# Reordered start-up of the attention projections: input loads, first layer norm, ones-row memsets and first transposes across five engines

A Trainium2 kernel in raw Bass, reviewed for correctness before it was run.

## The reference

~~~python
import numpy as np
import jax
import jax.numpy as jnp
def _softmax(x, axis=-1):
    return jax.nn.softmax(x, axis=axis)
def _gelu(x):
    return jax.nn.gelu(x, approximate=True)
def _silu(x):
    return jax.nn.silu(x)
def _sigmoid(x):
    return jax.nn.sigmoid(x)
def _layernorm(x, axis=-1, eps=1e-05):
    m = jnp.mean(x, axis=axis, keepdims=True)
    v = jnp.var(x, axis=axis, keepdims=True)
    return (x - m) / jnp.sqrt(v + eps)
def _scatter_add(tgt, idx, src, axis=0):
    return tgt.at[idx].add(src)
def _segment_sum(src, seg, n):
    return jax.ops.segment_sum(src, seg, n)
kernel_name = 'mk_flamingo_gated_d1_seqx_r4_0173ec'
def setup_inputs(seed: int=0):
    np.random.seed(seed)
    _w = jnp.asarray
    def _rec_inputs():
        import jax
        import jax.numpy as jnp
        _rk = jax.random.key(seed)
        x = 7.22e-05 + 1 * jax.random.normal(jax.random.fold_in(_rk, 1), (4, 512, 256), jnp.float32)
        _lenS = 512 - jax.random.randint(jax.random.fold_in(_rk, 7), (4,), 0, max(1, 512 // 4) + 1, jnp.int32)
        _lenS2 = 512 - jax.random.randint(jax.random.fold_in(_rk, 8), (4,), 0, max(1, 512 // 4) + 1, jnp.int32)
        _ctx_1024P = jax.random.normal(jax.random.fold_in(_rk, 11), (4, 16, 256), jnp.float32)
        _ctx_1024c = jax.random.dirichlet(jax.random.fold_in(_rk, 511), 0.3 * jnp.ones((16,), jnp.float32), (4, 512))
        _ctx_1024t = jnp.einsum('bsk,bkd->bsd', _ctx_1024c, _ctx_1024P)
        _ctx_1024t = _ctx_1024t * jax.lax.rsqrt(jnp.mean(jnp.square(_ctx_1024t)) + 1e-12) * 0.953939
        ctx_1024 = 4.13588e-05 + 0.999923 * (_ctx_1024t + 0.3 * jax.random.normal(jax.random.fold_in(_rk, 611), (4, 512, 256), jnp.float32))
        _g = jax.random.normal(jax.random.fold_in(_rk, 9001), (2, 1), jnp.float32)
        _g = jnp.sign(_g) * jnp.maximum(jnp.abs(_g), 1.0) + (_g == 0) * 1.0
        g_xattn = _g[0]
        g_ffn = _g[1]
        return (x, ctx_1024, g_xattn, g_ffn)
    x, ctx_1024, g_xattn, g_ffn = _rec_inputs()
    def _L0_xattn_setup():
        import jax, jax.numpy as jnp
        import numpy as np
        D_MODEL = 256
        NUM_HEADS = 16
        D_K = D_MODEL // NUM_HEADS
        def _split_heads(x):
            B, S, _ = x.shape
            return x.reshape(B, S, NUM_HEADS, D_K).transpose(0, 2, 1, 3)
        key = jax.random.key(seed)
        ks = jax.random.split(key, 11)
        B, S = (4, 512)
        s = 1.0 / np.sqrt(D_MODEL)
        return {'Q': jax.random.normal(ks[0], (B, S, D_MODEL), jnp.float32), 'K': jax.random.normal(ks[1], (B, S, D_MODEL), jnp.float32), 'V': jax.random.normal(ks[2], (B, S, D_MODEL), jnp.float32), 'Wq': jax.random.normal(ks[3], (D_MODEL, D_MODEL), jnp.float32) * s, 'bq': jax.random.normal(ks[4], (D_MODEL,), jnp.float32) * 0.01, 'Wk': jax.random.normal(ks[5], (D_MODEL, D_MODEL), jnp.float32) * s, 'bk': jax.random.normal(ks[6], (D_MODEL,), jnp.float32) * 0.01, 'Wv': jax.random.normal(ks[7], (D_MODEL, D_MODEL), jnp.float32) * s, 'bv': jax.random.normal(ks[8], (D_MODEL,), jnp.float32) * 0.01, 'Wo': jax.random.normal(ks[9], (D_MODEL, D_MODEL), jnp.float32) * s, 'bo': jax.random.normal(ks[10], (D_MODEL,), jnp.float32) * 0.01}
    _L0_xattn_all = _L0_xattn_setup()
    _L0_xattn_in = {k: v for k, v in _L0_xattn_all.items() if k in ('Wq', 'bq', 'Wk', 'bk', 'Wv', 'bv', 'Wo', 'bo')}
    del _L0_xattn_all
    def _L0_ffn_setup():
        import jax, jax.numpy as jnp
        import numpy as np
        E = 8
        TOPK = 2
        H = 256
        I = 256
        ISH = I * 2
        B, S = (2, 256)
        key = jax.random.key(seed)
        ks = jax.random.split(key, 7)
        s = 0.02
        return {'hidden_states': jax.random.normal(ks[0], (B, S, H), jnp.float32), 'w_router': jax.random.normal(ks[1], (H, E), jnp.float32) * s, 'fc1_w': jax.random.normal(ks[2], (E, H, 2 * I), jnp.float32) * s, 'fc2_w': jax.random.normal(ks[3], (E, I, H), jnp.float32) * s, 'gate_w': jax.random.normal(ks[4], (H, ISH), jnp.float32) * s, 'up_w': jax.random.normal(ks[5], (H, ISH), jnp.float32) * s, 'down_w': jax.random.normal(ks[6], (ISH, H), jnp.float32) * s}
    _L0_ffn_all = _L0_ffn_setup()
    _L0_ffn_in = {k: v for k, v in _L0_ffn_all.items() if k in ('w_router', 'fc1_w', 'fc2_w', 'gate_w', 'up_w', 'down_w')}
    del _L0_ffn_all
    return {'x': x, 'ctx_1024': ctx_1024, 'g_xattn': g_xattn, 'g_ffn': g_ffn, 'L0_xattn_Wq': _L0_xattn_in['Wq'], 'L0_xattn_bq': _L0_xattn_in['bq'], 'L0_xattn_Wk': _L0_xattn_in['Wk'], 'L0_xattn_bk': _L0_xattn_in['bk'], 'L0_xattn_Wv': _L0_xattn_in['Wv'], 'L0_xattn_bv': _L0_xattn_in['bv'], 'L0_xattn_Wo': _L0_xattn_in['Wo'], 'L0_xattn_bo': _L0_xattn_in['bo'], 'L0_ffn_w_router': _L0_ffn_in['w_router'], 'L0_ffn_fc1_w': _L0_ffn_in['fc1_w'], 'L0_ffn_fc2_w': _L0_ffn_in['fc2_w'], 'L0_ffn_gate_w': _L0_ffn_in['gate_w'], 'L0_ffn_up_w': _L0_ffn_in['up_w'], 'L0_ffn_down_w': _L0_ffn_in['down_w']}
def reference(x, ctx_1024, g_xattn, g_ffn, L0_xattn_Wq, L0_xattn_bq, L0_xattn_Wk, L0_xattn_bk, L0_xattn_Wv, L0_xattn_bv, L0_xattn_Wo, L0_xattn_bo, L0_ffn_w_router, L0_ffn_fc1_w, L0_ffn_fc2_w, L0_ffn_gate_w, L0_ffn_up_w, L0_ffn_down_w):
    import jax
    import jax.numpy as jnp
    def _L0_xattn_ref(Q, K, V, Wq, bq, Wk, bk, Wv, bv, Wo, bo):
        import jax, jax.numpy as jnp
        import numpy as np
        D_MODEL = 256
        NUM_HEADS = 16
        D_K = D_MODEL // NUM_HEADS
        def _split_heads(x):
            B, S, _ = x.shape
            return x.reshape(B, S, NUM_HEADS, D_K).transpose(0, 2, 1, 3)
        q = _split_heads(Q @ Wq.T + bq)
        k = _split_heads(K @ Wk.T + bk)
        v = _split_heads(V @ Wv.T + bv)
        scale = 1.0 / jnp.sqrt(jnp.asarray(D_K, jnp.float32))
        scores = jnp.einsum('bhqd,bhkd->bhqk', q, k) * scale
        attn = jax.nn.softmax(scores, axis=-1)
        ctx = jnp.einsum('bhqk,bhkd->bhqd', attn, v)
        B, H, S, Dk = ctx.shape
        ctx = ctx.transpose(0, 2, 1, 3).reshape(B, S, H * Dk)
        return ctx @ Wo.T + bo
    def _L0_ffn_ref(hidden_states, w_router, fc1_w, fc2_w, gate_w, up_w, down_w):
        import jax, jax.numpy as jnp
        import numpy as np
        E = 8
        TOPK = 2
        H = 256
        I = 256
        ISH = I * 2
        B, S = (2, 256)
        orig_shape = hidden_states.shape
        x = hidden_states.reshape(-1, orig_shape[-1])
        logits = x @ w_router
        top_logits, top_idx = jax.lax.top_k(logits, TOPK)
        scores = jax.nn.softmax(top_logits, axis=-1)
        flat_idx = top_idx.reshape(-1)
        sorted_idx = jnp.argsort(flat_idx)
        permuted = x[sorted_idx // TOPK]
        eid = flat_idx[sorted_idx]
        out_perm = jnp.zeros((permuted.shape[0], orig_shape[-1]), x.dtype)
        for e in range(E):
            m = (eid == e).astype(x.dtype)[:, None]
            h1 = permuted * m @ fc1_w[e]
            proj, gate = jnp.split(h1, 2, axis=-1)
            out_perm = out_perm + jax.nn.silu(proj) * gate @ fc2_w[e]
        unperm = jnp.zeros_like(out_perm).at[sorted_idx].set(out_perm)
        moe_out = (unperm.reshape(-1, TOPK, orig_shape[-1]) * scores[:, :, None]).sum(axis=1)
        moe_out = moe_out.reshape(orig_shape)
        shared = jax.nn.silu(hidden_states @ gate_w) * (hidden_states @ up_w) @ down_w
        return moe_out + shared
    x = x + jnp.tanh(g_xattn[0]) * _L0_xattn_ref(_layernorm(x, axis=-1), ctx_1024, ctx_1024, L0_xattn_Wq, L0_xattn_bq, L0_xattn_Wk, L0_xattn_bk, L0_xattn_Wv, L0_xattn_bv, L0_xattn_Wo, L0_xattn_bo)
    x = x + jnp.tanh(g_ffn[0]) * _L0_ffn_ref(_layernorm(x, axis=-1), L0_ffn_w_router, L0_ffn_fc1_w, L0_ffn_fc2_w, L0_ffn_gate_w, L0_ffn_up_w, L0_ffn_down_w)
    return x
_drawn_inputs = setup_inputs
def setup_inputs(seed=0):
    import zlib
    import numpy as np
    out = dict(_drawn_inputs(seed))
    spreads = {}
    factors = {'L0_xattn_bq': 8.0,
     'L0_xattn_bk': 8.0,
     'L0_xattn_bv': 8.0,
     'L0_xattn_bo': 7.774,
     'L0_ffn_w_router': 6.27,
     'L0_ffn_fc1_w': 5.414,
     'L0_ffn_fc2_w': 5.41,
     'L0_ffn_gate_w': 2.75,
     'L0_ffn_up_w': 2.721,
     'L0_ffn_down_w': 2.718}
    for name, (base, spread) in spreads.items():
        noise = np.random.default_rng([zlib.crc32(name.encode()), seed]).standard_normal(out[name].shape)
        drawn = base * np.exp(spread * noise) if base else spread * noise
        out[name] = jnp.asarray(drawn.astype(out[name].dtype))
    for name, factor in factors.items():
        out[name] = (out[name] * factor).astype(out[name].dtype)
    return out
~~~

## The kernel before

This version passed the check below.

Parts that the change does not touch are left out, as marked.

~~~python
from contextlib import ExitStack
import concourse.bass as bass
from concourse import mybir
P = 128
ALU = mybir.AluOpType
ACT = mybir.ActivationFunctionType
AX = mybir.AxisListType
F32 = mybir.dt.float32
BF16 = mybir.dt.bfloat16
U32 = mybir.dt.uint32
I32 = mybir.dt.int32
def flamingo_layer(nc, x, ctxT, g_xattn, g_ffn, WqT, bq, WkT, bk, WvT, bv, WoT, bo,
                   w_router, fc1_w, fc2_w, gate_w, up_w, down_w, out):
    B, S, D = x.shape
    H = 16
    DK = D // H
    T = B * S
    NT = T // P
    TB = S // P
    DC = D // P
    E = fc1_w.shape[0]
    I2 = fc1_w.shape[2]
    IE = I2 // 2
    ISH = gate_w.shape[1]
    IC = ISH // P
    G = 4
    NG = H // G
    GROUPS = B * NG
    TERMS = 6
    Q_PART = [0, 1, 2, 0, 1, 0]
    K_PART = [0, 0, 0, 1, 1, 2]
    KS = TERMS * DK
    KM = KS + 2
    VW = 2 * DK
    SLOTS = (2 * T + E * (P - 1)) // P
    UN = 3
    assert SLOTS % UN == 0
    PASSES = SLOTS // UN
    EPS = 1e-5
    q_scr = nc.dram_tensor("q_parts", (B, 3, D, S), BF16, kind="Internal").ap()
    k_scr = nc.dram_tensor("k_parts", (B, 3, D, S), BF16, kind="Internal").ap()
    v_scr = nc.dram_tensor("v_rows", (B, TB, P, H * VW), F32, kind="Internal").ap()
    slot_x = nc.dram_tensor("slot_x", (SLOTS * P, D), F32, kind="Internal").ap()
    slot_y = nc.dram_tensor("slot_y", (SLOTS * P, D), F32, kind="Internal").ap()
    with ExitStack() as stack:
        def sb(name, shape, dt=F32):
            return stack.enter_context(nc.sbuf_tensor(name, shape, dt))
        def sem(name):
            return stack.enter_context(nc.semaphore(name))
# ... lines 50 to 54 left out
        W = {n: sb(f"w_{n}", [P, DC, D]) for n in "qkvo"}
# ... lines 56 to 66 left out
        X = sb("X", [P, NT, D])
        CH = sb("CH", [P, NT, D])
        ZERO = sb("ZERO", [P, D])
# ... lines 70 to 78 left out
        PS = stack.enter_context(nc.psum_tensor("PS", [P, 8, 512], F32))
        fc1 = R3[:, :].rearrange("p (c e n) -> p c e n", c=DC, e=E)
        XN = R2[:, 0:2048].rearrange("p (s t d) -> p s t d", s=2, t=TB)
        XNT = R2[:, 2048:4096].rearrange("p (s c n) -> p s c n", s=2, c=DC)
        CT = R2[:, 4096:6144].rearrange("p (s c n) -> p s c n", s=2, c=DC)
        QF = R2[:, 6144:8192].rearrange("p (j n) -> p j n", j=4)
        VA = R3[:, 0:4096].rearrange("p (s t w) -> p s t w", s=2, t=TB)
        RQ = R3[:, 4096:5120].rearrange("p (j n) -> p j n", j=2)
        QP = R3[:, 5120:8192].bitcast(BF16).rearrange("p (j a n) -> p j a n", j=4, a=3)
        QS = [R1[:, 1024 * g:1024 * (g + 1)].bitcast(BF16).rearrange("p (h n) -> p h n", h=G) for g in range(NG)]
        KST = [R1[:, 4096 + 1024 * g:4096 + 1024 * (g + 1)].bitcast(BF16).rearrange("p (h n) -> p h n", h=G)
               for g in range(NG)]
        PT = R2[:, :].rearrange("p (k h n) -> p k h n", k=TB, h=G)
        VG = [R4[:, 512 * g:512 * (g + 1)].rearrange("p (k w) -> p k w", k=TB) for g in range(NG)]
        OT = [R4[:, 2048 + 512 * i:2048 + 512 * (i + 1)] for i in range(2)]
# ... lines 94 to 96 left out
        CTT = R2[:, 0:2048].rearrange("p (s c n) -> p s c n", s=2, c=DC)
        AO = R2[:, 2048:4096].rearrange("p (s n) -> p s n", s=4)
        H2T = R1[:, 0:4096].rearrange("p (c n) -> p c n", c=DC)
        SG = R2[:, 4096:5120].rearrange("p (s n) -> p s n", s=2)
        HS = R1[:, 4096:8192].rearrange("p (s c n) -> p s c n", s=2, c=IC)
        XG = R4[:, 0:768].rearrange("p (s d) -> p s d", s=UN)
        XGT = R4[:, 768:1536].rearrange("p (s d) -> p s d", s=UN)
        HE = R4[:, 1536:2304].rearrange("p (s d) -> p s d", s=UN)
        HET = R4[:, 2304:3072].rearrange("p (s d) -> p s d", s=UN)
        SE = R2[:, 5120:5888].rearrange("p (s d) -> p s d", s=UN)
        YE = R2[:, 5888:6656].rearrange("p (s d) -> p s d", s=UN)
        NGA = 8
        GA = R3[:, 0:2 * NGA * D].rearrange("p (s k d) -> p s k d", s=NGA, k=2)
        FO = R3[:, 4096:4096 + NGA * D].rearrange("p (s d) -> p s d", s=NGA)
        LG = sb("LG", [P, NT, E])
# ... lines 112 to 117 left out
        OH = sb("OH", [P, 3, NT, E])
        CU = sb("CU", [P, 2, NT, E])
# ... lines 120 to 129 left out
        w_in = {n: sem(f"w_in_{n}") for n in ("q", "k", "v", "o", "router", "shared", "fc1", "fc2", "small")}
        x_in = sems("x_in", B)
        ct_in = sems("ct_in", 2)
        const_ready, consts = sem("const_ready"), sem("consts")
        scaled = sem("scaled")
        ln_stats, ln_mv, ln_ve, ln_rstd = sem("ln_stats"), sem("ln_mv"), sem("ln_ve"), sem("ln_rstd")
        xn_ready, xt_done, xnt_ready = sem("xn_ready"), sem("xt_done"), sem("xnt_ready")
        qk_done, v_done = sem("qk_done"), sem("v_done")
        qf_ready, q1_ready, qr_ready, q2_ready, q3_ready = (sem(n) for n in ("qf_ready", "q1_ready", "qr_ready", "q2_ready", "q3_ready"))
        qp_out, va_out = sems("qp_out", 4), sems("va_out", 2)
        va_ready = sem("va_ready")
        va_ones = sem("va_ones")
        ld_group = sems("ld_group", NG)
        kones = sem("kones")
        smax_done, max_ready = sem("smax_done"), sem("max_ready")
        mt_done, m1_ready, m2_ready = sem("mt_done"), sem("m1_ready"), sem("m2_ready")
# ... lines 146 to 156 left out
        y_out = sems("y_out", UN)
        ga_in = sems("ga_in", 2 * NGA)
        fo1, fo_ready = sem("fo1"), sem("fo_ready")
        fo_out = sems("fo_out", NGA)
        block = stack.enter_context(nc.Block())
        def wait(eng, s, n):
            if not isinstance(n, int) or n > 0:
                eng.wait_ge(s, n)
        def over_slots(eng, step):
            for it in range(2):
                for u in range(UN):
                    step(it, u, it == 0, False)
            with eng.Fori(2, PASSES - 1) as it:
                for u in range(UN):
                    step(it, u, False, False)
            for u in range(UN):
                step(PASSES - 1, u, False, True)
        EARLY = 4 * G
        def smax_schedule(i, kt):
            s = 4 * i + 6 + kt
            return s if s < GROUPS * G else None
        OUT_AT = TB + 1
        M2_AT = 2 * TB + 2
        BE = B - 1
        COMBINED = (0, 1, 1, 2)
        AHEAD = 2
        ROUTE_DIFF = 2 * NT + 2
        ROUTE_OH = ROUTE_DIFF + 3
        ROUTE_POS = ROUTE_OH + 27
        ROUTE_EID = ROUTE_POS + 3
        @block.sync
        def _(sp):
            sp.dma_start(W["v"][:, :, :], WvT.rearrange("(c p) n -> p c n", p=P)).then_inc(w_in["v"], 16)
            sp.dma_start(W["k"][:, :, :], WkT.rearrange("(c p) n -> p c n", p=P)).then_inc(w_in["k"], 16)
            sp.dma_start(W["q"][:, :, :], WqT.rearrange("(c p) n -> p c n", p=P)).then_inc(w_in["q"], 16)
            sp.dma_start(CT[:, 1, :, :], ctxT[:, S:2 * S].rearrange("(c p) n -> p c n", p=P)).then_inc(ct_in[1], 16)
            for b in range(2, B):
                sp.dma_start(X[:, b * TB:(b + 1) * TB, :], x[b].rearrange("(t p) d -> p t d", p=P)).then_inc(x_in[b], 16)
            sp.dma_start(W["o"][:, :, :], WoT.rearrange("(c p) n -> p c n", p=P)).then_inc(w_in["o"], 16)
            def store_parts(b):
                sp.wait_ge(va_ready, TB * (b + 1))
                sp.dma_start(v_scr[b].rearrange("t p w -> p t w"), VA[:, b % 2, :, :]).then_inc(va_out[b % 2], 16)
                for j in range(4):
                    dst = k_scr if j < 2 else q_scr
                    sp.wait_ge(q1_ready, 4 * b + j + 1)
                    sp.wait_ge(q3_ready, 4 * b + j + 1)
                    sp.dma_start(dst[b, :, (j % 2) * P:(j % 2 + 1) * P, :].rearrange("a p n -> p a n"), QP[:, j, :, :])\
                      .then_inc(qp_out[j], 16)
            def parts_stored(b):
                for j in range(4):
                    sp.wait_ge(qp_out[j], 16 * (b + 1))
                sp.wait_ge(va_out[b % 2], 16 * (b // 2 + 1))
            def load_group(i):
                b, g = divmod(i, NG)
                if i >= NG:
                    sp.wait_ge(pv_done, TB * (i - NG + 1))
                rows = slice(g * G * DK, (g + 1) * G * DK)
                for t in range(TERMS):
                    sp.dma_start(QS[g][t * DK:(t + 1) * DK, :, :],
                                 q_scr[b, Q_PART[t], rows, :].rearrange("(h d) n -> d h n", h=G)).then_inc(ld_group[g], 16)
                    sp.dma_start(KST[g][t * DK:(t + 1) * DK, :, :],
                                 k_scr[b, K_PART[t], rows, :].rearrange("(h d) n -> d h n", h=G)).then_inc(ld_group[g], 16)
                sp.dma_start(VG[g][:, :, :], v_scr[b, :, :, g * G * VW:(g + 1) * G * VW].rearrange("t p w -> p t w"))\
                  .then_inc(ld_group[g], 16)
            def load_max(i):
                for part, s in ((0, m1_ready), (1, m2_ready)):
                    sp.wait_ge(s, i + 1)
                    sp.dma_start(QS[i % NG][KS + part:KS + part + 1, :, :].rearrange("p h n -> p (h n)"),
                                 mparts[:, i % 2, part, :]).then_inc(m_in[i % 2], 16)
            store_parts(0)
            parts_stored(0)
# ... lines 228 to 260 left out
            def slot_dmas(it, u, first, last):
                j = it * UN + u
                if not last:
                    sp.wait_ge(xg_t, j + 1)
                    sp.dma_start(XG[:, u, :], slot_x[bass.ds((j + UN) * P, P), :]).then_inc(xg_in[u], 16)
                if not (first and u == 0):
                    before_u = (u - 1) % UN
                    sp.wait_ge(y_ready, j)
                    sp.dma_start(slot_y[bass.ds((j - 1) * P, P), :], YE[:, before_u, :]).then_inc(y_out[before_u], 16)
            over_slots(sp, slot_dmas)
            sp.wait_ge(y_ready, SLOTS)
            sp.dma_start(slot_y[(SLOTS - 1) * P:SLOTS * P, :], YE[:, UN - 1, :]).then_inc(y_out[UN - 1], 16)
            for t in range(NT):
                b, q = divmod(t, TB)
                sp.wait_ge(fo_ready, t + 1)
                sp.dma_start(out[b, q * P:(q + 1) * P, :], FO[:, t % NGA, :]).then_inc(fo_out[t % NGA], 16)
            for n in range(NGA):
                sp.wait_ge(fo_out[n], 16 * (NT // NGA))
        @block.gpsimd
        def _(pool):
            nc.gpsimd.memset(ident[:, :], 0.0).then_inc(const_ready, 1)
            nc.gpsimd.memset(before[:, :], 1.0).then_inc(const_ready, 1)
            nc.gpsimd.memset(ones[:, :], 1.0).then_inc(consts, 1)
            nc.gpsimd.memset(minus_half[:, :], -0.5).then_inc(consts, 1)
            nc.gpsimd.memset(ZERO[:, :], 0.0).then_inc(zero_ready, 1)
            pool.wait_ge(const_ready, 2)
            nc.gpsimd.affine_select(out=ident[:, :], in_=ident[:, :], compare_op=ALU.not_equal, fill=1.0, base=0,
                                    pattern=[[-1, P]], channel_multiplier=1).then_inc(consts, 1)
            nc.gpsimd.affine_select(out=before[:, :], in_=before[:, :], compare_op=ALU.is_gt, fill=0.0, base=0,
                                    pattern=[[1, P]], channel_multiplier=-1).then_inc(consts, 1)
            nc.gpsimd.iota(io8[:, :], [[1, E]], base=0, channel_multiplier=0,
                           allow_small_or_imprecise_dtypes=True).then_inc(consts, 1)
            nc.gpsimd.iota(io16[:, :], [[P, NT]], base=0, channel_multiplier=0,
                           allow_small_or_imprecise_dtypes=True).then_inc(consts, 1)
            nc.gpsimd.iota(io40[:, :], [[1, SLOTS]], base=0, channel_multiplier=0,
                           allow_small_or_imprecise_dtypes=True).then_inc(consts, 1)
            nc.gpsimd.memset(VA[:, :, :, :], 1.0).then_inc(va_ones, 1)
            for g in range(NG):
                pool.wait_ge(kones, g) if g else pool.wait_ge(va_ones, 1)
                nc.gpsimd.memset(KST[g][KS:KM, :, :], 1.0).then_inc(kones, 1)
            pool.wait_ge(kones, NG)
            for b in range(B):
                pool.wait_ge(ln_ve, b + 1)
                sl = slice(b * TB, (b + 1) * TB)
                nc.gpsimd.tensor_tensor(rstd[:, sl], var_eps[:, sl], minus_half[:, sl], ALU.pow).then_inc(ln_rstd, 1)
            for b in range(B):
                pool.wait_ge(ln_ve, B + b + 1)
                sl = slice(b * TB, (b + 1) * TB)
                nc.gpsimd.tensor_tensor(rstd[:, sl], var_eps[:, sl], minus_half[:, sl], ALU.pow).then_inc(ln_rstd, 1)
            pool.wait_ge(dve_route, ROUTE_POS)
            pool.wait_ge(zero_out, 16)
            for t in range(NT):
                for k in range(2):
                    nc.gpsimd.indirect_dma_start(slot_x, bass.IndirectOffsetOnAxis(ap=pos[:, k, t:t + 1], axis=0),
                                                 CH[:, t, :], None).then_inc(scattered, 16)
            for u in range(UN):
                pool.wait_ge(y_out[u], 16 * (SLOTS // UN))
            for t in range(NT):
                for k in range(2):
                    if t >= NGA:
                        pool.wait_ge(fo_ready, t - NGA + 1)
                    nc.gpsimd.indirect_dma_start(GA[:, t % NGA, k, :], None, slot_y,
                                                 bass.IndirectOffsetOnAxis(ap=pos[:, k, t:t + 1], axis=0))\
                        .then_inc(ga_in[2 * (t % NGA) + k], 16)
        @block.scalar
        def _(act):
            act.dma_start(X[:, 0:TB, :], x[0].rearrange("(t p) d -> p t d", p=P)).then_inc(x_in[0], 16)
            act.dma_start(CT[:, 0, :, :], ctxT[:, 0:S].rearrange("(c p) n -> p c n", p=P)).then_inc(ct_in[0], 16)
            act.dma_start(X[:, TB:2 * TB, :], x[1].rearrange("(t p) d -> p t d", p=P)).then_inc(x_in[1], 16)
            for n, (t_, src) in enumerate(((bias_qk[:, 0, :], bq), (bias_qk[:, 1, :], bk))):
                act.dma_start(t_, src).then_inc(w_in["small"], 16)
            for t_, src in ((bv_row, bv), (bo_row, bo)):
                act.dma_start(t_[:, :], src.partition_broadcast(P)).then_inc(w_in["small"], 16)
            for n, src in enumerate((g_xattn, g_ffn)):
                act.dma_start(gates[:, n:n + 1], src.partition_broadcast(P)).then_inc(w_in["small"], 16)
            act.wait_ge(w_in["small"], 96)
            nc.scalar.activation(tg[:, :], gates[:, :], ACT.Tanh).then_inc(scaled, 1)
            nc.scalar.activation(bias_sc[:, 0, :], bias_qk[:, 0, :], ACT.Copy, scale=0.25).then_inc(scaled, 1)
            nc.scalar.activation(bias_sc[:, 1, :], bias_qk[:, 1, :], ACT.Copy).then_inc(scaled, 1)
            act.wait_ge(scaled, 3)
            def xnt_first(b):
                act.wait_ge(xt_done, 2 * b + 1)
                if b >= 2:
                    act.wait_ge(qk_done, 4 * (b - 1))
                nc.scalar.copy(XNT[:, b % 2, 0, :], PS[:, 0, :]).then_inc(xnt_ready, 1)
            xnt_first(0)
            for b in range(B):
                for j in range(4):
                    if j == 2 and b + 1 < B:
                        xnt_first(b + 1)
                    act.wait_ge(qk_done, 4 * b + j + 1)
                    if j == 1 and b + 2 < B:
                        act.wait_ge(v_done, 2 * (b + 1))
                        act.dma_start(CT[:, b % 2, :, :], ctxT[:, (b + 2) * S:(b + 3) * S]
                                      .rearrange("(c p) n -> p c n", p=P)).then_inc(ct_in[b % 2], 16)
                    if b:
                        act.wait_ge(qr_ready, 4 * (b - 1) + j + 1)
                    bias = bias_sc[:, 1 - j // 2, j % 2:j % 2 + 1]
                    scale = 1.0 if j < 2 else 0.25
                    nc.scalar.activation(QF[:, j, :], PS[:, 2 + j % 2, :], ACT.Identity, bias=bias, scale=scale).then_inc(qf_ready, 1)
                    if b:
                        act.wait_ge(qp_out[j], 16 * b)
                    nc.scalar.activation(QP[:, j, 0, :], PS[:, 2 + j % 2, :], ACT.Identity, bias=bias, scale=scale).then_inc(q1_ready, 1)
            def m_first(i):
                act.wait_ge(mt_done, i + 1)
                if i >= 2:
                    act.wait_ge(m_in[i % 2], 32 * (i // 2))
                nc.scalar.copy(mparts[:, i % 2, 0, :], PS[0:G * TB, 7, 0:P]).then_inc(m1_ready, 1)
            def out_copy(i):
                act.wait_ge(pv_done, TB * (i + 1))
                if i >= 2:
                    act.wait_ge(ot_t, i - 1)
                nc.scalar.copy(OT[i % 2], PS[:, 6, :]).then_inc(ot_ready, 1)
            for i in range(GROUPS):
                if i == 0:
                    m_first(0)
                for kt in range(TB):
                    for j in range(G):
                        act.wait_ge(st_done, G * (TB * i + kt) + j + 1)
                        if i:
                            act.wait_ge(pv_done, TB * (i - 1) + kt + 1)
                        nc.scalar.activation(PT[:, kt, j, :], PS[:, j, :], ACT.Exp).then_inc(exp_done, 1)
                        if j == 2 and kt == 0 and i:
                            out_copy(i - 1)
                        if j == 2 and kt == 2 and i + 1 < GROUPS:
                            m_first(i + 1)
            out_copy(GROUPS - 1)
# ... lines 388 to 417 left out
            def slot_acts(it, u, first, last):
# ... lines 419 to 422 left out
                nc.scalar.activation(SE[:, u, :], PS[:, 1 + u, 0:IE], ACT.Silu).then_inc(se_ready, 1)
                if not (last and u == UN - 1):
                    act.wait_ge(xg_t, j + 2)
                    nc.scalar.copy(XGT[:, (u + 1) % UN, :], PS[:, 0, 0:D]).then_inc(xgt_ready, 1)
                act.wait_ge(he_t, j + 1)
                nc.scalar.copy(HET[:, u, :], PS[:, 4, 0:IE]).then_inc(het_ready, 1)
            over_slots(act, slot_acts)
            for b in range(BE, B):
                for c in range(IC):
                    silu(b, c)
        @block.vector
        def _(dve):
            def layernorm(b, n0):
                sl = slice(b * TB, (b + 1) * TB)
                for t in range(TB):
                    nc.vector.bn_stats(stats[:, b * TB + t, :], X[:, b * TB + t, :]).then_inc(ln_stats, 1)
                dve.wait_ge(ln_stats, 4 * (n0 + b + 1))
                for t in range(TB):
                    nc.vector.bn_aggr(mv[:, b * TB + t, :], stats[:, b * TB + t, :]).then_inc(ln_mv, 1)
                dve.wait_ge(ln_mv, 4 * (n0 + b + 1))
                nc.vector.tensor_scalar(var_eps[:, sl], mv[:, sl, 1], EPS, None, ALU.add).then_inc(ln_ve, 1)
            def normalise(b, n0, dst, ready):
                dve.wait_ge(ln_rstd, n0 + b + 1)
                for t in range(TB):
                    tt = b * TB + t
                    nc.vector.tensor_scalar(dst(t), X[:, tt, :], mv[:, tt, 0:1], rstd[:, tt:tt + 1],
                                            ALU.subtract, ALU.mult).then_inc(ready, 1)
            def one_max(n):
                s, qt = divmod(n, TB)
                i, j = divmod(s, G)
                dve.wait_ge(smax_done, n + 1)
                if n % 16 == 0 and i >= 2:
                    dve.wait_ge(mt_done, i - 1)
                nc.vector.tensor_reduce(nmax[:, i % 2, j * TB + qt:j * TB + qt + 1], PS[:, 4 + n % 2, :], AX.X,
                                        ALU.max, negate=True).then_inc(max_ready, 1)
            early = iter(range(EARLY))
            def early_max(b):
                if b >= 2:
                    n = next(early, None)
                    if n is not None:
                        one_max(n)
            for b in range(2):
                dve.wait_ge(x_in[b], 16)
                layernorm(b, 0)
            normalise(0, 0, lambda t: XN[:, 0, t, :], xn_ready)
            dve.wait_ge(w_in["small"], 96)
            dve.wait_ge(va_ones, 1)
            dve.wait_ge(xt_done, 2)
            nc.vector.tensor_copy(XNT[:, 0, 1, :], PS[:, 1, :]).then_inc(xnt_ready, 1)
            for b in range(B):
                s = b % 2
                if b + 1 < B:
                    if b:
                        dve.wait_ge(xt_done, 2 * b)
                    normalise(b + 1, 0, lambda t: XN[:, (b + 1) % 2, t, :], xn_ready)
                if b >= 2:
                    dve.wait_ge(va_out[s], 16 * (b // 2))
                for t in range(TB):
                    dve.wait_ge(v_done, 2 * b + t // 2 + 1)
                    nc.vector.tensor_tensor(
                        VA[:, s, t, :].rearrange("p (h w) -> p h w", w=VW)[:, :, 0:DK],
                        PS[:, 6 + t // 2, (t % 2) * D:(t % 2 + 1) * D].rearrange("p (h w) -> p h w", w=DK),
                        bv_row[:, :].rearrange("p (h w) -> p h w", w=DK), ALU.add).then_inc(va_ready, 1)
                    early_max(b)
                for j in range(4):
                    n = 4 * b + j
                    dve.wait_ge(qf_ready, n + 1)
                    dve.wait_ge(q1_ready, n + 1)
                    if n >= 2:
                        dve.wait_ge(q3_ready, n - 1)
                    nc.vector.tensor_tensor(RQ[:, n % 2, :], QF[:, j, :], QP[:, j, 0, :], ALU.subtract).then_inc(qr_ready, 1)
                    dve.wait_ge(qr_ready, n + 1)
                    if b:
                        dve.wait_ge(qp_out[j], 16 * b)
                    nc.vector.tensor_copy(QP[:, j, 1, :], RQ[:, n % 2, :]).then_inc(q2_ready, 1)
                    early_max(b)
                    dve.wait_ge(q2_ready, n + 1)
                    nc.vector.tensor_tensor(QP[:, j, 2, :], RQ[:, n % 2, :], QP[:, j, 1, :], ALU.subtract).then_inc(q3_ready, 1)
                    if j == 1 and b + 1 < B:
                        dve.wait_ge(xt_done, 2 * b + 4)
                        if b >= 1:
                            dve.wait_ge(qk_done, 4 * b)
                        nc.vector.tensor_copy(XNT[:, (b + 1) % 2, 1, :], PS[:, 1, :]).then_inc(xnt_ready, 1)
                if b + 2 < B:
                    dve.wait_ge(x_in[b + 2], 16)
                    layernorm(b + 2, 0)
            def head_max(s):
                for qt in range(TB):
                    one_max(TB * s + qt)
            def m_second(i):
                dve.wait_ge(m1_ready, i + 1)
                nc.vector.tensor_tensor(mparts[:, i % 2, 1, :], PS[0:G * TB, 7, 0:P], mparts[:, i % 2, 0, :],
                                        ALU.subtract).then_inc(m2_ready, 1)
            def denominators(i):
                dve.wait_ge(ot_t, i + 1)
                if i >= 2:
                    dve.wait_ge(ctx_ready, TB * (i - 1))
                o = PS[:, 7, :].rearrange("p (q h w) -> p q h w", q=TB, h=G)
                nc.vector.reciprocal(rden[:, i % 2, :, :], o[:, :, :, DK]).then_inc(rden_ready, 1)
            def head_out(i, qt):
                b, g = divmod(i, NG)
                dve.wait_ge(rden_ready, i + 1)
                o = PS[:, 7, qt * P:(qt + 1) * P].rearrange("p (h w) -> p h w", h=G)
# ... lines 526 to 534 left out
            for i in range(GROUPS):
                for kt in range(TB):
                    s = smax_schedule(i, kt)
                    for qt in range(TB):
                        if s is not None:
                            one_max(TB * s + qt)
                        if i:
# ... lines 542 to 544 left out
                            elif 0 < n <= TB:
                                head_out(i - 1, n - 1)
                        if TB * kt + qt == M2_AT and i + 1 < GROUPS:
                            m_second(i + 1)
            denominators(GROUPS - 1)
# ... lines 550 to 558 left out
            def residual(b):
# ... lines 560 to 572 left out
                dve.wait_ge(x1_ready, 2 * b + 2)
                layernorm(b, B)
            def h2t_second(b):
                dve.wait_ge(h2_t, 2 * b + 2)
# ... lines 577 to 594 left out
            for b in range(B):
                ctt_second(b)
                if b:
                    normalise(b - 1, B, lambda t: CH[:, (b - 1) * TB + t, :], h2_ready)
                residual(b)
                if b:
                    h2t_second(b - 1)
                    if b < B - 1:
                        logits(b - 1)
            normalise(B - 1, B, lambda t: CH[:, (B - 1) * TB + t, :], h2_ready)
            logits(B - 2)
            for c in range(AHEAD):
# ... lines 607 to 686 left out
            def slot_products(it, u, first, last):
# ... lines 688 to 693 left out
                elif not first:
                    slot_result(it - 1, UN - 1, isinstance(it, int) and it == 1)
            over_slots(dve, slot_products)
            slot_result(PASSES - 1, UN - 1, False)
# ... lines 698 to 712 left out
                for _ in range(tiles):
                    combine(next(done))
            for h in range(2):
                shared_out(B - 1, h)
                combine(next(done))
            for t in done:
                combine(t)
        @block.tensor
        def _(pe):
            mm = nc.tensor.matmul
            pe.wait_ge(consts, 3)
            def rows_transpose(b):
                for c in range(DC):
                    pe.wait_ge(xn_ready, TB * (b + 1))
                    if b:
                        pe.wait_ge(xnt_ready, 2 * b)
                    for t in range(TB):
                        last = nc.tensor.transpose(PS[:, c, t * P:(t + 1) * P], XN[:, b % 2, t, c * P:(c + 1) * P], ident[:, :])
                    last.then_inc(xt_done, 1)
            def scores_for_max(n):
                s, qt = divmod(n, TB)
                i, j = divmod(s, G)
                b, g = divmod(i, NG)
                if j == 0 and qt == 0:
                    pe.wait_ge(ld_group[g], 16 * (2 * TERMS + 1) * (b + 1))
                if n >= 2:
                    pe.wait_ge(max_ready, n - 1)
                mm(PS[:, 4 + n % 2, :], QS[g][0:KS, j, qt * P:(qt + 1) * P], KST[g][0:KS, j, :],
                   start=True, stop=True).then_inc(smax_done, 1)
            early = iter(range(EARLY))
            def early_scores(b):
                if b >= 2:
                    n = next(early, None)
                    if n is not None:
                        scores_for_max(n)
            rows_transpose(0)
            for b in range(B):
                s = b % 2
                pe.wait_ge(w_in["v"], 16)
                pe.wait_ge(ct_in[s], 16 * (b // 2 + 1))
                for t in range(TB):
                    if b:
                        pe.wait_ge(va_ready, TB * b)
                    for c in range(DC):
                        last = mm(PS[:, 6 + t // 2, (t % 2) * D:(t % 2 + 1) * D], CT[:, s, c, t * P:(t + 1) * P],
                                  W["v"][:, c, :], start=(c == 0), stop=(c == DC - 1))
                    if t % 2:
                        last.then_inc(v_done, 1)
                    early_scores(b)
                for j in range(4):
                    n = 4 * b + j
                    if j == 2:
                        if b + 1 < B:
                            rows_transpose(b + 1)
                        pe.wait_ge(xnt_ready, 2 * (b + 1))
                    if n >= 2:
                        pe.wait_ge(q1_ready, n - 1)
                    pe.wait_ge(w_in["k" if j < 2 else "q"], 16)
                    w, src = (W["k"], CT) if j < 2 else (W["q"], XNT)
                    for c in range(DC):
                        last = mm(PS[:, 2 + j % 2, :], w[:, c, (j % 2) * P:(j % 2 + 1) * P], src[:, s, c, :],
                                  start=(c == 0), stop=(c == DC - 1))
                    last.then_inc(qk_done, 1)
                    early_scores(b)
            def max_transpose(i):
                pe.wait_ge(max_ready, TB * G * (i + 1))
                if i == 0:
                    pe.wait_ge(va_ready, TB * B)
                if i >= 2:
                    pe.wait_ge(ctx_ready, TB * (i - 1))
                nc.tensor.transpose(PS[0:G * TB, 7, 0:P], nmax[:, i % 2, :], ident[:, :]).then_inc(mt_done, 1)
            def values(i, kt):
                g = i % NG
                pe.wait_ge(exp_done, G * (TB * i + kt + 1))
                if kt == 0 and i:
                    pe.wait_ge(ot_ready, i)
                if kt == 0 and i == 0:
                    pe.wait_ge(va_ready, TB * B)
                for j in range(G):
                    last = mm(PS[32 * j:32 * j + VW, 6, :], VG[g][:, kt, j * VW:(j + 1) * VW], PT[:, kt, j, :],
                              start=(kt == 0), stop=(kt == TB - 1), tile_position=(0, 32 * j))
                last.then_inc(pv_done, 1)
            def out_transpose(i):
                pe.wait_ge(ot_ready, i + 1)
                pe.wait_ge(m2_ready, min(i + 2, GROUPS))
                wait(pe, ctx_ready, TB * i)
                for qt in range(TB):
# ... lines 800 to 807 left out
            for i in range(GROUPS):
                b, g = divmod(i, NG)
                pe.wait_ge(m_in[i % 2], 32 * (i // 2 + 1))
                if i < NG:
                    pe.wait_ge(kones, g + 1)
                def scores(kt, j):
                    n = G * (TB * i + kt) + j
                    if n >= G:
                        pe.wait_ge(exp_done, n - G + 1)
                    mm(PS[:, j, :], KST[g][0:KM, j, kt * P:(kt + 1) * P], QS[g][0:KM, j, :],
                       start=True, stop=True).then_inc(st_done, 1)
                for kt in range(TB):
                    s = smax_schedule(i, kt)
                    mx = [lambda n=TB * s + qt: scores_for_max(n) for qt in range(TB)] if s is not None else \
                        [lambda: None] * TB
                    scores(kt, 0)
                    scores(kt, 1)
# ... lines 825 to 829 left out
                    elif i:
                        values(i - 1, TB - 1)
                    if kt == 1 and i:
                        out_transpose(i - 1)
                    mx[2]()
                    if kt == 2 and i + 1 < GROUPS:
                        max_transpose(i + 1)
                    scores(kt, 3)
# ... lines 838 to 840 left out
            def ctx_transpose(b):
                for c in range(DC):
                    pe.wait_ge(ctx_ready, TB * NG * (b + 1))
                    if b == 0:
                        pe.wait_ge(exp_done, G * TB * GROUPS)
                    else:
                        pe.wait_ge(ctt_ready, 2 * b)
                    for t in range(TB):
# ... lines 849 to 930 left out
            def transpose_rows(it, u, first):
                pe.wait_ge(xg_in[u], (it + 1) * 16)
                if not (first and u == 0):
                    pe.wait_ge(xgt_ready, it * UN + u)
                for c in range(DC):
# ... lines 936 to 946 left out
            def slot_matmuls(it, u, first, last):
# ... lines 948 to 955 left out
                last_mm.then_inc(h1_done, 1)
                if not (last and u == UN - 1):
                    pe.reg_load(expert[(u + 1) % UN], eid[0:1, bass.ds(j + 1, 1)])
                if u < UN - 1:
# ... lines 960 to 964 left out
                elif not first:
                    second_product(it - 1, UN - 1, isinstance(it, int) and it == 1)
                pe.wait_ge(he_ready, j + 1)
                if not (first and u == 0):
                    pe.wait_ge(het_ready, j)
                for c in range(IE // P):
# ... lines 971 to 983 left out
_INS = ['x', 'ctx_1024T', 'g_xattn', 'g_ffn', 'WqT', 'bq', 'WkT', 'bk', 'WvT', 'bv', 'WoT', 'bo',
        'w_router', 'fc1_w', 'fc2_w', 'gate_w', 'up_w', 'down_w']
def kernel(**inputs):
# ... lines 987 to 990 left out
    B, S, D = a['x'].shape
# ... lines 992 to 996 left out
    for n in 'qkvo':
        b = a[f'L0_xattn_b{n}']
        laid += [a[f'L0_xattn_W{n}'].T, b.reshape(-1, P).T if n in 'qk' else b]
    laid += [a[f'L0_ffn_{n}'] for n in ('w_router', 'fc1_w', 'fc2_w', 'gate_w', 'up_w', 'down_w')]
    nc = _bacc.Bacc("TRN2", target_bir_lowering=False, num_devices=1)
    arrays, args = {}, []
    for name, v in zip(_INS, laid):
        v = _np.ascontiguousarray(v)
        arrays[f"in_{name}_dram"] = v
        args.append(nc.dram_tensor(f"in_{name}_dram", v.shape, mybir.dt.from_np(v.dtype), kind="ExternalInput").ap())
    args.append(nc.dram_tensor("out_dram", (B, S, D), F32, kind="ExternalOutput").ap())
# ... lines 1008 to 1011 left out
~~~

## The change

The change shortens the prologue of the fused layer. The value and first key projection need only the context and the weights, so PE now runs them without waiting for the first layer norm, and the transposes of normalised `x` move to just before key chunk `j == 1` of batch 0. The load of `x[1]` moves from the Activation queue to the SP queue. GpSimd computes the first-phase `rstd` before it fills the constant rows of `KST`, which are needed only much later by the score matmuls.

~~~diff
--- before.py
+++ after.py
@@ -188,8 +188,9 @@
         def _(sp):
             sp.dma_start(W["v"][:, :, :], WvT.rearrange("(c p) n -> p c n", p=P)).then_inc(w_in["v"], 16)
             sp.dma_start(W["k"][:, :, :], WkT.rearrange("(c p) n -> p c n", p=P)).then_inc(w_in["k"], 16)
             sp.dma_start(W["q"][:, :, :], WqT.rearrange("(c p) n -> p c n", p=P)).then_inc(w_in["q"], 16)
+            sp.dma_start(X[:, TB:2 * TB, :], x[1].rearrange("(t p) d -> p t d", p=P)).then_inc(x_in[1], 16)
             sp.dma_start(CT[:, 1, :, :], ctxT[:, S:2 * S].rearrange("(c p) n -> p c n", p=P)).then_inc(ct_in[1], 16)
             for b in range(2, B):
                 sp.dma_start(X[:, b * TB:(b + 1) * TB, :], x[b].rearrange("(t p) d -> p t d", p=P)).then_inc(x_in[b], 16)
             sp.dma_start(W["o"][:, :, :], WoT.rearrange("(c p) n -> p c n", p=P)).then_inc(w_in["o"], 16)
@@ -294,16 +295,16 @@
                            allow_small_or_imprecise_dtypes=True).then_inc(consts, 1)
             nc.gpsimd.iota(io40[:, :], [[1, SLOTS]], base=0, channel_multiplier=0,
                            allow_small_or_imprecise_dtypes=True).then_inc(consts, 1)
             nc.gpsimd.memset(VA[:, :, :, :], 1.0).then_inc(va_ones, 1)
-            for g in range(NG):
-                pool.wait_ge(kones, g) if g else pool.wait_ge(va_ones, 1)
-                nc.gpsimd.memset(KST[g][KS:KM, :, :], 1.0).then_inc(kones, 1)
-            pool.wait_ge(kones, NG)
             for b in range(B):
                 pool.wait_ge(ln_ve, b + 1)
                 sl = slice(b * TB, (b + 1) * TB)
                 nc.gpsimd.tensor_tensor(rstd[:, sl], var_eps[:, sl], minus_half[:, sl], ALU.pow).then_inc(ln_rstd, 1)
+            for g in range(NG):
+                pool.wait_ge(kones, g) if g else pool.wait_ge(ln_rstd, B)
+                nc.gpsimd.memset(KST[g][KS:KM, :, :], 1.0).then_inc(kones, 1)
+            pool.wait_ge(kones, NG)
             for b in range(B):
                 pool.wait_ge(ln_ve, B + b + 1)
                 sl = slice(b * TB, (b + 1) * TB)
                 nc.gpsimd.tensor_tensor(rstd[:, sl], var_eps[:, sl], minus_half[:, sl], ALU.pow).then_inc(ln_rstd, 1)
@@ -325,9 +326,8 @@
         @block.scalar
         def _(act):
             act.dma_start(X[:, 0:TB, :], x[0].rearrange("(t p) d -> p t d", p=P)).then_inc(x_in[0], 16)
             act.dma_start(CT[:, 0, :, :], ctxT[:, 0:S].rearrange("(c p) n -> p c n", p=P)).then_inc(ct_in[0], 16)
-            act.dma_start(X[:, TB:2 * TB, :], x[1].rearrange("(t p) d -> p t d", p=P)).then_inc(x_in[1], 16)
             for n, (t_, src) in enumerate(((bias_qk[:, 0, :], bq), (bias_qk[:, 1, :], bk))):
                 act.dma_start(t_, src).then_inc(w_in["small"], 16)
             for t_, src in ((bv_row, bv), (bo_row, bo)):
                 act.dma_start(t_[:, :], src.partition_broadcast(P)).then_inc(w_in["small"], 16)
@@ -342,11 +342,12 @@
                 act.wait_ge(xt_done, 2 * b + 1)
                 if b >= 2:
                     act.wait_ge(qk_done, 4 * (b - 1))
                 nc.scalar.copy(XNT[:, b % 2, 0, :], PS[:, 0, :]).then_inc(xnt_ready, 1)
-            xnt_first(0)
             for b in range(B):
                 for j in range(4):
+                    if j == 1 and b == 0:
+                        xnt_first(0)
                     if j == 2 and b + 1 < B:
                         xnt_first(b + 1)
                     act.wait_ge(qk_done, 4 * b + j + 1)
                     if j == 1 and b + 2 < B:
@@ -460,21 +461,16 @@
                 if b >= 2:
                     n = next(early, None)
                     if n is not None:
                         one_max(n)
-            for b in range(2):
-                dve.wait_ge(x_in[b], 16)
-                layernorm(b, 0)
-            normalise(0, 0, lambda t: XN[:, 0, t, :], xn_ready)
+            dve.wait_ge(x_in[0], 16)
+            layernorm(0, 0)
             dve.wait_ge(w_in["small"], 96)
             dve.wait_ge(va_ones, 1)
-            dve.wait_ge(xt_done, 2)
-            nc.vector.tensor_copy(XNT[:, 0, 1, :], PS[:, 1, :]).then_inc(xnt_ready, 1)
             for b in range(B):
                 s = b % 2
-                if b + 1 < B:
-                    if b:
-                        dve.wait_ge(xt_done, 2 * b)
+                if 0 < b < B - 1:
+                    dve.wait_ge(xt_done, 2 * b)
                     normalise(b + 1, 0, lambda t: XN[:, (b + 1) % 2, t, :], xn_ready)
                 if b >= 2:
                     dve.wait_ge(va_out[s], 16 * (b // 2))
                 for t in range(TB):
@@ -483,10 +479,18 @@
                         VA[:, s, t, :].rearrange("p (h w) -> p h w", w=VW)[:, :, 0:DK],
                         PS[:, 6 + t // 2, (t % 2) * D:(t % 2 + 1) * D].rearrange("p (h w) -> p h w", w=DK),
                         bv_row[:, :].rearrange("p (h w) -> p h w", w=DK), ALU.add).then_inc(va_ready, 1)
                     early_max(b)
+                if b == 0:
+                    normalise(0, 0, lambda t: XN[:, 0, t, :], xn_ready)
                 for j in range(4):
                     n = 4 * b + j
+                    if j == 1 and b == 0:
+                        dve.wait_ge(x_in[1], 16)
+                        layernorm(1, 0)
+                        dve.wait_ge(xt_done, 2)
+                        nc.vector.tensor_copy(XNT[:, 0, 1, :], PS[:, 1, :]).then_inc(xnt_ready, 1)
+                        normalise(1, 0, lambda t: XN[:, 1, t, :], xn_ready)
                     dve.wait_ge(qf_ready, n + 1)
                     dve.wait_ge(q1_ready, n + 1)
                     if n >= 2:
                         dve.wait_ge(q3_ready, n - 1)
@@ -744,9 +748,8 @@
                 if b >= 2:
                     n = next(early, None)
                     if n is not None:
                         scores_for_max(n)
-            rows_transpose(0)
             for b in range(B):
                 s = b % 2
                 pe.wait_ge(w_in["v"], 16)
                 pe.wait_ge(ct_in[s], 16 * (b // 2 + 1))
@@ -760,8 +763,10 @@
                         last.then_inc(v_done, 1)
                     early_scores(b)
                 for j in range(4):
                     n = 4 * b + j
+                    if j == 1 and b == 0:
+                        rows_transpose(0)
                     if j == 2:
                         if b + 1 < B:
                             rows_transpose(b + 1)
                         pe.wait_ge(xnt_ready, 2 * (b + 1))
~~~

## The check

The check is the build for the chip, then a run in the instruction-level simulator with its race detector on. The run must end, and the outputs must be finite and agree with the reference within bounds. The ways it can end:

A. it passes
B. a data race: two accesses to the same memory (SBUF, PSUM or DRAM) that nothing orders, a PSUM bank conflict among them
C. a semaphore race: a wait that different increments can meet, or an increment or clear that is not ordered with a wait and can change what the wait sees
D. deadlock or hang: instructions wait on each other for ever, whether the build finds the cycle, the simulator stops, or the run times out
E. NaN or inf turns up in an output or on the way
F. wrong values: finite, but they differ from the reference by more than the check allows
G. a read of memory that was never written or still holds another tile's data, or an access out of bounds
H. the build refuses the kernel: no space, an operand or instruction that the hardware rules do not allow, or a check of the builder such as low-precision accumulation
I. the chip stops the program with an error

## The review, before the run

**Deadlock, batch 0.**
- PE runs the v products, then k chunk 0 (`qk_done` 1), then `rows_transpose(0)`, which needs `xn_ready` 4.
- DVE gives that after the four VA adds, which need `v_done` 2 (with `w_in["small"]` 96 and `va_ones` 1 waited for before them), and `ln_rstd` 1.
- ACT handles j=0 on `qk_done` 1, then `xnt_first(0)` on `xt_done` 1, then `qk_done` 2.
- At j=1 DVE runs `layernorm(1, 0)`, waits `xt_done` 2, copies `XNT` and normalises batch 1. This gives `xn_ready` 8 and the second `xnt_ready`, and `rows_transpose(1)` needs both.
- DVE's later wait for `xt_done` 4 comes after that. No cycle.

**Semaphore counts.**
- The layer norms still run in the order 0, 1, 2, 3, so `4 * (n0 + b + 1)` holds.
- `xnt_ready` cannot reach 2 through `xnt_first(1)`. That needs `xt_done` 3, whose transposes themselves wait for `xnt_ready` 2.
- `0 < b < B - 1` keeps the normalisations of batches 2 and 3 and the `xt_done` 2*b wait before `XN` is reused.
- `x_in[1]` still receives one 16.

**PSUM.** Banks 0/1 hold transposes, 2/3 projections and 6/7 v products. Bank 2 is rewritten only after `q1_ready` 1, and banks 0/1 only after `xnt_ready` 2. Banks 6/7 wait for `va_ready` 4. Safe.

**`KST` ones rows.** The memsets now wait for `ln_rstd` 4, which comes after `layernorm(3, 0)` at the end of DVE's b=1 trip. They may overlap `load_group` DMAs and the early score matmuls. Those touch partitions 0 to 95, while the memset touches 96 and 97. PE still waits `kones` g+1 before it reads `0:KM`, long after the projections. Safe, with no cycle.

**CT reuse.** The reload of `CT[:, 0]` still waits for `qk_done` 2 and `v_done` 2. Safe.

**`minus_half`: least trust.**
- GpSimd writes it with `nc.gpsimd.memset(minus_half[:, :], -0.5).then_inc(consts, 1)`. GpSimd reads it in `nc.gpsimd.tensor_tensor(rstd[:, sl], var_eps[:, sl], minus_half[:, sl], ALU.pow)`.
- Before the change, `pool.wait_ge(va_ones, 1)`, the `kones` chain and `pool.wait_ge(kones, NG)` stood between them. They wait on Pool instructions issued after the memset, so their completion implied its completion.
- The change moves the `kones` waits behind the pow loop and drops the `va_ones` wait. Two waits remain between the write and the first read.
- `pool.wait_ge(const_ready, 2)` counts only the `ident` and `before` memsets, both issued before `minus_half`.
- `pool.wait_ge(ln_ve, 1)` is met by DVE after `x_in[0]`, `ln_stats` 4 and `ln_mv` 4. None of these follows anything on Pool, because DVE's own `dve.wait_ge(va_ones, 1)` now comes after `layernorm(0, 0)`.
- So for b=0 no semaphore path leads from the write of `minus_half[:, 0:4]` to its read. For b=1 DVE has passed `va_ones` before it raises `ln_ve` to 2, so only the first pow is exposed.

The rest of the kernel guards same-engine dependences: `const_ready` before `affine_select`, `scaled` before ACT reads `bias_sc`, and `qr_ready` and `q2_ready` on DVE. A detector that orders accesses by completed semaphores rather than program order will report this read.

The counter-argument is real. The GPSIMD Engine Reference in the Trainium skill says each Q7 core takes its own 16 partitions in turn, and that stale reads arise when a different core wrote them. Here writer and reader share partitions, with several Pool instructions between, so values should come out right. Passing depends on the detector accepting that. A Pool wait on `consts` (2 or more) or on `va_ones` before the first pow would close the gap.

**Numerics, shapes, uninitialised reads.** The arithmetic is unchanged. `XNT`, `XN`, `VA` and the `KST` ones rows are each written before their guarded reads.

Chances: A 33%, B 58%, C 3%, D 2%, E 1%, F 1%, G 1%, H 0.5%, I 0.5%.

Forecast: B.

## The result

The version failed with a data race.

~~~text
RaceCondition: Single-core race (core 0)
READ(minus_half) without proper synchronization with prior op WRITE(minus_half) which is Pool instruction #8, but this READ is only synchronized with Pool instructions through #6.
Prior Instruction I-578 :  PL Memset out=[dt.float32@minus_half_set:[[16, 128], [1, 16]]] mode=Const constant=3204448256  update:S[consts]++1
Current Instruction I-590 :  PL TensorTensor wait:S[ln_ve]>=1 out=[dt.float32@rstd_set:[[16, 128], [1, 4]]] in=[dt.float32@var_eps_set:[[16, 128], [1, 4]], dt.float32@minus_half_set:[[16, 128], [1, 4]]] op=AluOpType.pow  update:S[ln_rstd]++1
~~~

## The repair

A later version passed the same check. Against the failing version:

~~~diff
--- before.py
+++ after.py
@@ -290,18 +290,19 @@
             nc.gpsimd.affine_select(out=before[:, :], in_=before[:, :], compare_op=ALU.is_gt, fill=0.0, base=0,
                                     pattern=[[1, P]], channel_multiplier=-1).then_inc(consts, 1)
             nc.gpsimd.iota(io8[:, :], [[1, E]], base=0, channel_multiplier=0,
                            allow_small_or_imprecise_dtypes=True).then_inc(consts, 1)
             nc.gpsimd.iota(io16[:, :], [[P, NT]], base=0, channel_multiplier=0,
                            allow_small_or_imprecise_dtypes=True).then_inc(consts, 1)
             nc.gpsimd.iota(io40[:, :], [[1, SLOTS]], base=0, channel_multiplier=0,
                            allow_small_or_imprecise_dtypes=True).then_inc(consts, 1)
             nc.gpsimd.memset(VA[:, :, :, :], 1.0).then_inc(va_ones, 1)
+            pool.wait_ge(va_ones, 1)
             for b in range(B):
                 pool.wait_ge(ln_ve, b + 1)
                 sl = slice(b * TB, (b + 1) * TB)
                 nc.gpsimd.tensor_tensor(rstd[:, sl], var_eps[:, sl], minus_half[:, sl], ALU.pow).then_inc(ln_rstd, 1)
             for g in range(NG):
                 pool.wait_ge(kones, g) if g else pool.wait_ge(ln_rstd, B)
                 nc.gpsimd.memset(KST[g][KS:KM, :, :], 1.0).then_inc(kones, 1)
             pool.wait_ge(kones, NG)
             for b in range(B):
~~~

## Why

**The fault.** GpSimd fills the exponent table with `nc.gpsimd.memset(minus_half[:, :], -0.5).then_inc(consts, 1)`. It reads the table back in `nc.gpsimd.tensor_tensor(rstd[:, sl], var_eps[:, sl], minus_half[:, sl], ALU.pow)`. After the change, no completed semaphore orders the first such read behind the write.

**What ordered them before.** In the earlier version the `KST` memsets stood ahead of the first pow loop. Their loop opened with `pool.wait_ge(va_ones, 1)` and was followed by `pool.wait_ge(kones, NG)`. `va_ones` is raised by the `VA` memset, which GpSimd issues after the `minus_half` memset. None of these waits named `minus_half`; they covered it because they waited on later Pool instructions. That version passed.

**What the change removed.** The `KST` loop moved behind the pow loop, and its first wait became `pool.wait_ge(ln_rstd, B)`. Two kinds of wait were left in front of the pow.

- `pool.wait_ge(const_ready, 2)` counts the `ident` and `before` memsets, the first and second Pool memsets in code order. `minus_half` is the fourth.
- `pool.wait_ge(ln_ve, b + 1)` is 1 for b=0. DVE raises it at the end of `layernorm(0, 0)`, after `x_in[0]`, `ln_stats` 4 and `ln_mv` 4. DVE reaches `dve.wait_ge(va_ones, 1)` only later, so nothing from Pool comes back through this path.

**The message.** The current instruction carries `wait:S[ln_ve]>=1` and writes four columns of `rstd`, so it is trip b=0. The prior one has `constant=3204448256`, which is 0xBF000000, or -0.5 in fp32. The write is "Pool instruction #8" and the read is synchronized "through #6". The two are two apart, as the fourth memset (`minus_half`) and the second (`before`) are. So the coverage ends exactly where `const_ready` 2 ends.

For b=1 DVE has passed `va_ones` before it raises `ln_ve` to 2, so by the code only the first trip is exposed.

**The repair.** The one added line, `pool.wait_ge(va_ones, 1)`, stands between the `VA` memset and the pow loop. It makes GpSimd wait for a Pool instruction issued after the `minus_half` write, which restores the cover the old `kones` loop gave. It is a real wait on a completion, so it cures the missing order and does not merely quiet the checker. The pow already stood behind the `VA` memset in Pool program order, so the new layout survives.

**What has nothing to do with it.** All other hunks remain in the version that passed: the `x[1]` load on the SP queue, the moved `xnt_first(0)`, the DVE layer norms and normalisations, and `rows_transpose(0)` at `j == 1`. The `KST` memsets also stay behind the pow loop. Moving them did harm through the waits that the pow loop lost with them: the `va_ones` wait was dropped and the `kones` waits moved behind it.

**What is not settled.** A wait on `consts` at 2 in the same place would be narrower, but it was not run. No values from the failing version are shown, so nothing printed tells whether its output would have been right.

## On a chip

Probably only the checker objects, though no chip run is shown. By the Trainium skill's GPSIMD Engine Reference each Q7 core works on its own 16 partitions and starts an instruction after finishing its share of the one before, and the measured stale reads involve partitions a different core wrote. Here write and read cover the same 128 partitions with seven Pool instructions between them in the code, but the page does not state outright that a same-core read needs no wait.

## The review in hindsight

The review named the buffer, the trip and the letter. The deciding step was to list the waits left in front of the first pow and ask what each one counts: "`pool.wait_ge(const_ready, 2)` counts only the `ident` and `before` memsets". It then followed `ln_ve` 1 back through DVE and found nothing from Pool behind it. The message's "#8" against "through #6" is that count.

It gave passing 33% on the ground that each Q7 core reads only what it wrote. The guards it quoted itself, such as `const_ready` before `affine_select`, pointed the other way: each orders an engine's read behind that engine's own write of the same tensor.

One wording misleads. It says DVE's `dve.wait_ge(va_ones, 1)` "now comes after `layernorm(0, 0)`", as though the change had put it there. In the version before, that wait also followed both layer norms. What covered the read was Pool's own waits, so taking them from in front of the pow was enough to open the gap. The forecast does not depend on this slip.

## What to carry to other kernels

When a block of instructions is moved, list the waits that move with it and ask what else stood behind them; here the waits around the `KST` memsets were the only semaphore waits that ordered the first read of an unrelated constant behind its write. For each read after the new place, name the wait or explicit drain that covers the write, directly or through a later compute instruction of the writing engine, even when writer and reader are on one engine. The race detector here did not take program order on GpSimd as an order between a write and a read. Check the first loop trip by itself, since later trips may be covered by another engine's waits.
